# A change to a kernel

A Trainium2 kernel in Tile. Each change is traced through the code before it is run; then its result is given, and at the end why.

## The inputs

The reference program's inputs, by name, type and shape:

~~~text
x: float32 [4, 512, 256]
ctx_1024: float32 [4, 512, 256]
L0_xattn_Wq: float32 [256, 32]
L0_xattn_bq: float32 [32]
L0_xattn_Wk: float32 [256, 32]
L0_xattn_bk: float32 [32]
L0_xattn_Wv: float32 [256, 32]
L0_xattn_bv: float32 [32]
L0_xattn_Wo: float32 [32, 256]
L0_xattn_bo: float32 [256]
L0_ffn_ln_gamma: float32 [256]
L0_ffn_ln_beta: float32 [256]
L0_ffn_Wr: float32 [8, 256]
L0_ffn_W12: float32 [8, 2048, 256]
L0_ffn_W3: float32 [8, 256, 1024]
L1_xattn_Wq: float32 [256, 256]
L1_xattn_bq: float32 [256]
L1_xattn_Wkv: float32 [256, 512]
L1_xattn_bkv: float32 [512]
L1_xattn_Wout: float32 [256, 256]
L1_xattn_bout: float32 [256]
L1_ffn_gate_w: float32 [15, 256]
L1_ffn_fc1_w: float32 [15, 512, 256]
L1_ffn_fc1_b: float32 [15, 512]
L1_ffn_geglu_mult: float32 [15, 256]
L1_ffn_fc2_w: float32 [15, 256, 256]
L1_ffn_fc2_b: float32 [15, 256]
L1_ffn_s_fc1_w: float32 [1024, 256]
L1_ffn_s_fc1_b: float32 [1024]
L1_ffn_s_geglu_mult: float32 [512]
L1_ffn_s_fc2_w: float32 [256, 512]
L1_ffn_s_fc2_b: float32 [256]
~~~

## The kernel

This version passes the check below. Parts that the changes do not touch are left out, as marked.

~~~python
import math
from contextlib import ExitStack
import numpy as np
import concourse.bass as bass
import concourse.tile as tile
from concourse import mybir
from concourse.masks import make_identity, make_upper_triangular
from concourse._compat import with_exitstack
F32 = mybir.dt.float32
I32 = mybir.dt.int32
U32 = mybir.dt.uint32
AF = mybir.ActivationFunctionType
ALU = mybir.AluOpType
AX = mybir.AxisListType
ENG = mybir.EngineType
PSUM = bass.MemoryType.PSUM
DRAM = bass.MemoryType.DRAM
P = 128
B, S, D = 4, 512, 256
T = B * S
NT = T // P
TB = S // P
DC = D // P
EPS = 1e-5
ATTN = {
# ... lines 26 to 28 left out
PAIR = 2 * P
E0, K0, F0 = 8, 2, 1024
CAP = max(1, math.ceil(math.ceil(T * K0 * 1.25) / E0))
PAIRS0 = -(-CAP // PAIR)
REGION0 = PAIRS0 * PAIR
SLOTS = E0 * REGION0 + 2 * PAIR
EXTRA0 = T * K0 // PAIR - 1
CLAMP = 10000.0
NOWHERE = 1 << 24
E1, K1, F1 = 15, 3, 256
E1S = E1 + 2
FC = F1 // P
PAIRS1 = T // PAIR
EXTRA1 = T * K1 // PAIR - 1
ROW = D + 2
ALWAYS0, THEN0 = 9, (10, 11, 12, EXTRA0)
ALWAYS1, THEN1 = 15, (16, 17, 19, EXTRA1)
WROW = DC * 2 * F1 + 2 * FC
@with_exitstack
def decoder_kernel(ctx: ExitStack, tc: tile.TileContext, a: dict, out: bass.AP):
    nc = tc.nc
    const = ctx.enter_context(tc.tile_pool(name="const", bufs=1))
    small = ctx.enter_context(tc.tile_pool(name="small", bufs=4))
    dram = ctx.enter_context(tc.tile_pool(name="dram", bufs=1, space=DRAM))
    def after(ins, earlier, reason):
        for e in earlier:
            tc.add_manual_dep(
                ins, e.name,
                mybir.DependencyInfo(mybir.DependencyClass.Sync, mybir.DependencyReason.DATA),
                reason=reason,
            )
    x = [const.tile([P, TB, D], F32, name=f"x{b}") for b in range(B)]
    ctxT = [const.tile([P, DC, S], F32, name=f"ctxT{b}") for b in range(B)]
    def load(name, eng=None, pool=const, tag=None):
        src = a[name]
        t = pool.tile(list(src.shape), F32, name=tag or name, tag=tag or name)
        (eng or nc.sync).dma_start(t, src)
        return t
    def load_row(name, eng=None):
        src = a[name]
        t = const.tile([P, src.shape[1]], F32, name=name)
        (eng or nc.sync).dma_start(t, src.to_broadcast([P, src.shape[1]]))
        return t
    aw = {}
    def load_attention(L, names):
        for n in names:
            aw[L, n] = (load_row if n in ("bv", "bo") else load)(f"{n}{L}")
    nc.sync.dma_start(x[0], a["x"][0])
    load_attention(0, ("Wq", "bq", "mask", "bo"))
    nc.sync.dma_start(ctxT[0], a["ctxT"][0])
    load_attention(0, ("Wk", "bk", "Wv", "bv", "Wo"))
    for b in range(1, B):
        nc.sync.dma_start(x[b], a["x"][b])
        inputs = nc.sync.dma_start(ctxT[b], a["ctxT"][b]).ins
    load_attention(1, ("Wq", "Wk", "Wv", "bq", "bk", "mask", "bv", "Wo", "bo"))
    affine0 = load("affine0")
    wr0 = load("WrT0")
    mult1 = load("mult1")
    gw = load("gateT")
    fc2b = load("fc2b")
    ident = const.tile([P, P], F32, name="ident")
    make_identity(nc, ident)
    upper = const.tile([P, P], F32, name="upper")
    make_upper_triangular(nc, upper, 1.0, diag=False)
    ones = const.tile([P, P], F32, name="ones")
    nc.gpsimd.memset(ones, 1.0)
    def ramp(name, shape, pattern, base=0):
        t = const.tile([P, *shape], F32, name=name)
        nc.gpsimd.iota(t, pattern=pattern, base=base, channel_multiplier=0, allow_small_or_imprecise_dtypes=True)
        return t
    expert0 = ramp("expert0", (TB, K0, E0), [[0, TB], [0, K0], [1, E0]])
    slot0 = ramp("slot0", (TB, E0), [[0, TB], [REGION0, E0]])
    drop0 = ramp("drop0", (TB, E0), [[0, TB], [T - REGION0, E0]], SLOTS)
    token0 = const.tile([P, NT, K0], I32, name="token0")
    nc.gpsimd.iota(token0, pattern=[[P, NT], [T, K0]], base=0, channel_multiplier=1)
    expert1 = ramp("expert1", (TB, K1, E1), [[0, TB], [0, K1], [1, E1]])
    slot1 = ramp("slot1", (TB, E1), [[0, TB], [T, E1]])
    token1 = const.tile([P, NT, K1], I32, name="token1")
    nc.gpsimd.iota(token1, pattern=[[P, NT], [T, K1]], base=0, channel_multiplier=1)
    earlier = const.tile([P, E1, E1], F32, name="earlier")
    nc.gpsimd.memset(earlier, 1.0)
    nc.gpsimd.affine_select(
        out=earlier, in_=earlier, compare_op=ALU.is_gt, fill=0.0,
        base=0, pattern=[[1, E1], [-1, E1]], channel_multiplier=0,
    )
    slots = dram.tile([SLOTS + E0 * T, ROW], F32, name="slots")
    y0 = dram.tile([K0 * T, D], F32, name="y0")
    xs = dram.tile([E1 * T + 2 * PAIR, ROW], F32, name="xs")
    y1 = dram.tile([K1 * T, D], F32, name="y1")
    w2s = dram.tile([E1S, P, FC * D], F32, name="w2s")
    early = ExitStack()
    w0p = [early.enter_context(tc.tile_pool(name="w0p", bufs=1))]
    def load_w0(j, e):
        pool = w0p[j % 2]
        w12 = pool.tile([P, DC, 2 * F0], F32, name="w12", tag="w12")
        w3 = pool.tile([P, F0 // P, D], F32, name="w3", tag="w3")
        for t, src in ((w12, a["W12T"]), (w3, a["W3T"])):
            if not isinstance(e, int):
                src = src[bass.ds(e, 1)].rearrange("o p c n -> p (o c) n")
            else:
                src = src[e]
            nc.sync.dma_start(t, src)
        return w12, w3
    filling = ExitStack()
    zp = filling.enter_context(tc.tile_pool(name="fill", bufs=1))
    EB = 4
    empty = zp.tile([P, EB, ROW], F32, name="empty")
    nc.gpsimd.memset(empty, 0.0)
    nc.gpsimd.memset(empty[:, :, D : D + 1].bitcast(I32), NOWHERE)
    zero = zp.tile([P, EB * D], F32, name="zero")
    nc.gpsimd.memset(zero, 0.0)
    def fill(rows, n, src):
        done = []
        for r in range(0, n, EB * P):
            done.append(
                nc.sync.dma_start(rows[r : r + EB * P, :].rearrange("(p k) d -> p (k d)", p=P), src).ins
            )
            after(done[-1], [inputs], "loads first")
        return done
    zeros = fill(slots, SLOTS, empty.rearrange("p k d -> p (k d)"))
    zerosy = fill(y0, K0 * T, zero)
    zeros1 = fill(xs, E1 * T + 2 * PAIR, empty.rearrange("p k d -> p (k d)"))
    V, PEP = "beside", "TensorE"
    def layer_norm(i, apply, eng, twice=False):
        n = i.shape[1]
        mv = small.tile([P, n, 2], F32, name="mv", tag="mv")
        for k in range(n):
            yield V
            st = small.tile([P, 6], F32, name="st", tag="st")
            nc.vector.bn_stats(st, i[:, k, :])
            nc.vector.bn_aggr(mv[:, k, :], st)
        yield V
        ve = small.tile([P, n], F32, name="ve", tag="ve")
        if twice:
            nc.vector.tensor_scalar(ve, mv[:, :, 1], 1.0 + EPS, EPS * EPS, ALU.mult, ALU.add)
        else:
            nc.vector.tensor_scalar(ve, mv[:, :, 1], EPS, None, ALU.add)
        r = small.tile([P, n], F32, name="r", tag="r")
        nc.vector.tensor_scalar(r.bitcast(I32), ve.bitcast(I32), 1, None, ALU.logical_shift_right)
        nc.vector.tensor_scalar(r.bitcast(I32), r.bitcast(I32), -1.0, float(0x5F3759DF), ALU.mult, ALU.add)
        t = small.tile([P, n], F32, name="t", tag="t")
        for _ in range(3):
            eng.tensor_tensor(t, ve, r, ALU.mult)
            eng.tensor_tensor(t, t, r, ALU.mult)
            eng.tensor_scalar(t, t, -0.5, 1.5, ALU.mult, ALU.add)
            eng.tensor_tensor(r, r, t, ALU.mult)
        shift = small.tile([P, n], F32, name="shift", tag="shift")
        eng.tensor_tensor(shift, mv[:, :, 0], r, ALU.mult)
        eng.tensor_scalar(shift, shift, -1.0, None, ALU.mult)
        for k in range(n):
            yield V
            apply(k, r[:, k : k + 1], shift[:, k : k + 1])
    def scaled(o, pt, c):
        g, b = affine0[:, 0, c : c + 1], affine0[:, 1, c : c + 1]
        if c % 2 == 0:
            nc.vector.tensor_scalar(o, pt, g, b, ALU.mult, ALU.add)
        else:
            nc.scalar.activation(o, pt, AF.Identity, bias=b, scale=g)
    class Routing:
        def __init__(self, n, k, gate, expert, slot, token, rows, fills):
            self.n, self.k, self.gate, self.expert, self.slot = n, k, gate, expert, slot
            self.token, self.rows, self.fills = token, rows, fills
            self.past, self.puts, self.xT = {}, [], {}
    def route(f, b, pool, bank):
        n, K, first = f.n, f.k, f is ffn0
        rows = pool.tile([P, TB, K, ROW], F32, name="rows", tag="rows")
        def apply(k, scale, shift):
            nc.scalar.activation(
                rows[:, k, :, :D], x[b][:, k, :].unsqueeze(1).to_broadcast([P, K, D]), AF.Identity,
                bias=shift, scale=scale,
            )
        yield from layer_norm(x[b], apply, nc.gpsimd if b < B - 1 else nc.vector, twice=first)
        nc.gpsimd.tensor_copy(rows[:, :, :, D], f.token[:, b * TB : (b + 1) * TB, :].bitcast(F32))
        xT = f.xT[b]
        for c in range(DC):
            yield PEP
            pt = bank([P, S])
            for k in range(TB):
                nc.tensor.transpose(pt[:, k * P : (k + 1) * P], rows[:, k, 0, c * P : (c + 1) * P], ident)
            if first:
                scaled(xT[:, c, :], pt, c)
            else:
                (nc.vector.tensor_copy if c == 0 else nc.scalar.copy)(xT[:, c, :], pt)
        logits = pool.tile([P, TB, n], F32, name="logits", tag="logits")
# ... lines 213 to 228 left out
        m = small.tile([P, TB], F32, name="sm_max", tag="sm_max")
        nc.vector.tensor_reduce(m, logits, AX.X, ALU.max)
        ex = pool.tile([P, TB, n], F32, name="ex", tag="ex")
# ... lines 232 to 234 left out
        top = pool.tile([P, TB, 8], F32, name="top", tag="top")
        index = pool.tile([P, TB, 8], U32, name="index", tag="index")
# ... lines 237 to 242 left out
        number = small.tile([P, TB, K], F32, name="number", tag="number")
        nc.vector.tensor_copy(number, index[:, :, :K])
        chosen = pool.tile([P, TB, K, n], F32, name="chosen", tag="chosen")
# ... lines 246 to 248 left out
        picked = pool.tile([P, TB, n], F32, name="picked", tag="picked")
        nc.vector.tensor_reduce(picked, chosen.rearrange("p t k e -> p t e k"), AX.X, ALU.add)
        past = pool.tile([P, TB + 1, n], F32, name="past", tag="past", bufs=2)
# ... lines 252 to 259 left out
        total = small.tile([P, TB], F32, name="sm_sum", tag="sm_sum")
        nc.vector.tensor_reduce(total, ex, AX.X, ALU.add)
        if first:
            nc.vector.tensor_scalar(total, total, 1e-12, None, ALU.add)
        nc.vector.reciprocal(total, total)
        weight = rows[:, :, :, D + 1]
        nc.vector.tensor_tensor(
            weight, top[:, :, :K], total.unsqueeze(2).to_broadcast([P, TB, K]), ALU.mult
        )
        if not first:
            yield V
            s = small.tile([P, TB], F32, name="top_sum", tag="top_sum")
            nc.vector.tensor_reduce(s, weight, AX.X, ALU.add)
            nc.vector.tensor_scalar(s, s, 1e-20, None, ALU.add)
            nc.vector.reciprocal(s, s)
            nc.vector.tensor_tensor(weight, weight, s.unsqueeze(2).to_broadcast([P, TB, K]), ALU.mult)
            by = pool.tile([P, TB, K, n], F32, name="by", tag="by")
# ... lines 277 to 279 left out
            comb = pool.tile([P, TB, n + 1], F32, name="comb", tag="comb")
# ... lines 281 to 289 left out
        place = pool.tile([P, TB, n], F32, name="place", tag="place")
# ... lines 291 to 301 left out
        at = small.tile([P, TB, K], F32, name="at", tag="at")
        nc.vector.tensor_reduce(at, chosen, AX.X, ALU.add)
        put = pool.tile([P, TB, K], I32, name="put", tag="put")
        nc.vector.tensor_copy(put, at)
        for k in range(TB):
            yield V
            for j in range(K):
                ins = nc.gpsimd.indirect_dma_start(
                    out=f.rows,
                    out_offset=bass.IndirectOffsetOnAxis(ap=put[:, k, j : j + 1], axis=0),
                    in_=rows[:, k, j, :],
                    in_offset=None,
                ).ins
                after(ins, f.fills, "empty rows under the rows")
                group = "puts" if first else "puts1"
                tc.declare_no_dep(ins, group=group, reason="disjoint rows")
                tc.add_to_no_dep_group(group, ins)
                f.puts.append(ins)
        if not first:
            yield PEP
            pc = bank([P, S])
# ... lines 323 to 327 left out
    def extras(f, pool, bank, pairs, count):
# ... lines 329 to 331 left out
        def tile(*shape):
            tile.n += 1
            return pool.tile([1, *shape], F32, name=f"extras{tile.n}")
        tile.n = 0
        steps, no, named, rows = tile(n, pairs - 1), tile(count, n), tile(count, n), tile(n)
        def ramp1(t, pattern, base=0):
            nc.gpsimd.iota(t, pattern=pattern, base=base, channel_multiplier=0, allow_small_or_imprecise_dtypes=True)
        ramp1(steps, [[0, n], [PAIR, pairs - 1]], PAIR)
        ramp1(no, [[1, count], [0, n]])
        ramp1(named, [[0, count], [1, n]])
        ramp1(rows, [[pairs, n]], 1 - empty)
        held = tile(n)
        nc.vector.tensor_copy(held, number[:1])
# ... lines 345 to 358 left out
        nc.vector.tensor_tensor(one, one, other, ALU.mult)
        nc.vector.tensor_tensor(rows, rows, start, ALU.subtract)
        nc.vector.tensor_tensor(no, no, rows.unsqueeze(1).to_broadcast([1, count, n]), ALU.add)
        nc.vector.tensor_tensor(no, no, one, ALU.mult)
        nc.vector.tensor_tensor(named, named, one, ALU.mult)
        of, at = tile(count), tile(count)
        nc.vector.tensor_reduce(of, named, AX.X, ALU.add)
        nc.vector.tensor_reduce(at, no, AX.X, ALU.add)
        nc.vector.tensor_scalar(at, at, float(empty), None, ALU.add)
        whole = pool.tile([1, 2 * count + 1], I32, name="whole")
        nc.vector.tensor_copy(whole[:, :count], of)
        nc.vector.tensor_copy(whole[:, count : 2 * count], at)
        nc.vector.tensor_copy(whole[:, 2 * count :], end[:, n - 1 : n])
        return whole[:, 2 * count :], whole[:, :count], whole[:, count : 2 * count]
    def pipeline(always, then, how_many, fetch, turn, hidden, output):
        def run(lo, hi):
            for p in range(lo - 2, hi + 1):
                if lo <= p + 2 < hi:
                    fetch(p + 2)
                if lo <= p + 1 < hi:
                    turn(p + 1)
                if lo <= p < hi:
                    hidden(p)
                if lo <= p - 1 < hi:
                    output(p - 1)
        with tc.manual_schedule(engines={ENG.PE, ENG.DVE, ENG.Activation}):
            needed = how_many()
            run(0, always)
            with ExitStack() as open_:
                lo = always
                for hi in then:
                    open_.enter_context(tc.If(needed > lo))
                    run(lo, hi)
                    lo = hi
    LEAD = 11
    def attention(L, begin, behind):
        p = ATTN[L]
        H, HD, G, STEP, HELP = p["H"], p["HD"], p["G"], p["STEP"], p["HELP"]
        W = {n: aw[L, n] for n in ("Wq", "Wk", "Wv", "Wo", "bq", "bk", "bv", "bo", "mask")}
        shared = L == 0
        VR = HD + 1
        pools = ExitStack()
        ap = pools.enter_context(tc.tile_pool(name=f"at{L}", bufs=2))
        wp = pools.enter_context(tc.tile_pool(name=f"atw{L}", bufs=3))
        ps_sc = pools.enter_context(tc.tile_pool(name=f"ps_sc{L}", bufs=6, space=PSUM))
        ps_av = pools.enter_context(tc.tile_pool(name=f"ps_av{L}", bufs=1, space=PSUM))
        ps_m = pools.enter_context(tc.tile_pool(name=f"ps_m{L}", bufs=1, space=PSUM))
        negmax = []
        for s in range(2):
            t = ap.tile([P, TB, P], F32, name=f"negmax{s}", bufs=1)
            nc.gpsimd.memset(t, 0.0)
            negmax.append(t)
        vs = []
        for i in range(2):
            v = ap.tile([P, TB, H * 32], F32, name=f"v{i}", bufs=1)
# ... lines 414 to 420 left out
            else:
                nc.gpsimd.memset(r[:, :, HD : HD + 1], 1.0)
            vs.append(v)
        banks[0] = lambda shape: ps_m.tile(shape, F32, name="bank", tag="misc")
        xnT, q, k, qa, av, o, oT = {}, {}, {}, {}, {}, {}, {}
        going = []
        def normalize(b):
            yield from begin(b)
            xn = ap.tile([P, TB, D], F32, name="xn", tag="xn", bufs=1)
            xnT[b] = (xn, ap.tile([P, DC, S], F32, name="xnT", tag="xnT"))
            def apply(k, scale, shift):
                nc.scalar.activation(xn[:, k, :], x[b][:, k, :], AF.Identity, bias=shift, scale=scale)
            yield from layer_norm(x[b], apply, nc.gpsimd if b else nc.vector)
            yield V
            nc.gpsimd.tensor_tensor(x[b], x[b], W["bo"].unsqueeze(1).to_broadcast([P, TB, D]), ALU.add)
        def turn(b, c):
            xn, t = xnT[b]
            pt = ps_m.tile([P, S], F32, name="pt", tag="misc")
            for i in range(TB):
                nc.tensor.transpose(pt[:, i * P : (i + 1) * P], xn[:, i, c * P : (c + 1) * P], ident)
            nc.scalar.copy(t[:, c, :], pt)
        def values(b, half):
# ... lines 443 to 445 left out
            pv = ps_m.tile([P, len(kts), n], F32, name="pv", tag="misc")
# ... lines 447 to 470 left out
        def project(b, g, n):
            rhs = xnT[b][1] if n == "q" else ctxT[b]
            pp = ps_m.tile([P, S], F32, name="pp", tag="misc")
# ... lines 474 to 478 left out
            for s in range(2):
                if n == "k" and shared and s:
                    k[b, g, s] = k[b, g, 0]
                    continue
                t = wp.tile([P, S], F32, name=n + "T", tag=n + "T", bufs=4)
                one = n == "k" and shared
                nc.scalar.activation(
                    t, pp, AF.Identity, bias=W["b" + n][:, 2 * g + s : 2 * g + s + 1],
# ... lines 487 to 489 left out
        def maximum(u, i, j2):
# ... lines 491 to 493 left out
            sc = ps_sc.tile([P, S], F32, name="sc", tag="sc")
# ... lines 495 to 502 left out
        def helper(u):
            b, g, s = u
            pt = ps_m.tile([P, S], F32, name="ptm", tag="misc")
            for qt in range(TB):
                nc.tensor.transpose(pt[:, qt * P : (qt + 1) * P], negmax[s][:, qt, :], ident)
            t = wp.tile([P, S], F32, name="qa", tag="qa", bufs=2)
            nc.vector.tensor_tensor(t, pt, q.pop(u), ALU.add)
            qa[u] = t
        es = {}
        def exponential(u, i, j2):
            kt, jj = divmod(i, 2)
            j = 2 * jj + j2
            sc = ps_sc.tile([P, S], F32, name="sct", tag="sc")
            nc.tensor.matmul(
                sc, k[u][32 * j : 32 * j + 32, kt * P : (kt + 1) * P], qa[u][32 * j : 32 * j + 32, :],
                start=True, stop=True,
            )
            t = wp.tile([P, S], F32, name="es", tag="es", bufs=12)
            nc.scalar.activation(t, sc, AF.Exp, scale=p["scale"])
            es[u, kt, j] = t
        def weigh(u, kt):
            b, g, s = u
            first, last = (s == 0, s == 1) if shared else (True, True)
            if kt == 0 and first:
                av[b, g] = ps_av.tile([P, S], F32, name="av", tag="av")
            for j in range(4):
                h = 32 * (8 * g + 2 * j + s)
                nc.tensor.matmul(
                    av[b, g][32 * j : 32 * j + 32, :], vs[b % 2][:, kt, h : h + 32],
                    es[u, kt, j],
                    start=(first and kt == 0), stop=(last and kt == TB - 1),
                )
        def divide(u):
            b, g, s = u
            avs = wp.tile([P, S], F32, name="avs", tag="avs", bufs=2)
            nc.scalar.copy(avs, av[b, g])
            def rest():
                pa = ps_m.tile([P, TB, P], F32, name="pa", tag="misc")
# ... lines 541 to 545 left out
                rec = small.tile([P, TB * 4, n], F32, name="rec", tag="rec")
                nc.vector.reciprocal(rec, r[:, :, :, HD])
                if (b not in o):
                    o[b] = ap.tile([P, TB, H * HD], F32, name="o", tag="o")
# ... lines 550 to 554 left out
                else:
# ... lines 556 to 560 left out
                    )
            return rest
        KO = min(P, H * HD)
        def turn_back(b, c):
            pt = ps_m.tile([P, S], F32, name="po_t", tag="misc")
            for qt in range(TB):
                nc.tensor.transpose(pt[:KO, qt * P : (qt + 1) * P], o[b][:, qt, c * KO : (c + 1) * KO], ident)
            if c == 0:
                oT[b] = ap.tile([P, G, S], F32, name="oT", tag="oT")
            nc.scalar.copy(oT[b][:KO, c, :], pt[:KO, :])
        def output(b, half):
            po = ps_m.tile([P, 2, D], F32, name="po", tag="misc")
            for i in range(2):
                qt = 2 * half + i
                for c in range(G):
                    nc.tensor.matmul(
                        po[:, i, :], oT[b][:KO, c, qt * P : (qt + 1) * P], W["Wo"][:KO, c, :],
                        start=(c == 0), stop=(c == G - 1),
                    )
            xs = x[b][:, 2 * half : 2 * half + 2, :]
            nc.vector.tensor_tensor(xs, po, xs, ALU.add)
            if half == 1:
                work = behind(b)
                kind = next(work, None)
                if kind:
                    going.append([work, kind])
        units = [(b, g, s) for b in range(B) for g in range(G) for s in range(2)]
        N = len(units)
        U = 2 * G
        starts, rest, tasks = {}, {}, []
        def task(lo, hi, f, *needs):
            tasks.append((lo, hi, f, needs))
            return tasks[-1]
        rests = {}
        for n, u in enumerate(units):
            task(8 * n - 4, 8 * n - 1, lambda u=u: helper(u))
            if not shared or u[2] == 1:
                rests[u] = task(8 * n + 10, 8 * n + 15, lambda u=u: rest.pop(u)())
        for b in range(B):
            at = 8 * U * b - LEAD
            starts[at - 26] = [lambda b=b: normalize(b)]
            turned = [task(at - 14, at - 6, lambda b=b, c=c: turn(b, c)) for c in range(DC)]
            for g in range(G):
                at = 8 * (U * b + 2 * g) - LEAD
                task(at - 5, at - 1, lambda b=b, g=g: project(b, g, "k"))
                task(at - 5, at - 1, lambda b=b, g=g: project(b, g, "q"), *turned)
            at = 8 * U * b
            for half in range(1 if shared else 2):
                task(at - 10, at + 2, lambda b=b, half=half: values(b, half))
            end = at + 8 * U
            back = [
                task(end + 2, end + 14, lambda b=b, c=c: turn_back(b, c), *[r for u, r in rests.items() if u[0] == b])
                for c in range(G)
            ]
            for half in range(2):
                task(end + 2, end + 18 + half, lambda b=b, half=half: output(b, half), *back)
        def choose(t, pending):
            able = [w for w in pending if w[0] <= t and not any(y in pending for y in w[3])]
            return min(able, key=lambda w: w[1], default=None)
        def meets(t, pending, every):
            pending = list(pending)
            while pending:
                one = choose(t, pending) if every or t % 2 == 0 else None
                if one:
                    pending.remove(one)
                if any(w[1] <= t for w in pending):
                    return False
                t += 1
            return True
        steps, t, pending = {}, min(w[0] for w in tasks), list(tasks)
        while pending:
            near = [y for y in pending if y[0] < t + 24]
            if t % 2 == 0 or not meets(t + 1, near, False):
                one = choose(t, pending)
                if one:
                    pending.remove(one)
                    steps[t] = one[2]
            assert not any(w[1] <= t for w in pending), (L, t)
            t += 1
        t, last = min(min(steps), min(starts)), max(max(steps), 8 * N + 12)
        with tc.manual_schedule(engines={ENG.PE, ENG.DVE, ENG.Activation}):
            while t <= last or (going and L == 0):
                for j2 in range(2):
                    n, i = divmod(t + LEAD, 8)
# ... lines 645 to 649 left out
                n, i = divmod(t - 3, 8)
                if 0 <= n < N and i % 2 == 0:
                    u = units[n]
                    weigh(u, i // 2)
                    if i == 6 and (not shared or u[2] == 1):
                        rest[u] = divide(u)
                free = t not in steps
                if not free:
                    steps[t]()
                for start in starts.get(t, []):
                    work = start()
                    going.append([work, next(work)])
                for w in list(going):
                    for _ in range(2):
                        if w[1] == PEP:
                            if not free:
                                break
                            free = False
                        w[1] = next(w[0], None)
                        if w[1] is None:
                            going.remove(w)
                            break
                t += 1
        pools.close()
        return [w[0] for w in going]
    def nothing(*_):
        return iter(())
    banks = [None]
    def bank(shape):
        return banks[0](shape)
    ffn0 = Routing(E0, K0, wr0, expert0, slot0, token0, slots, zeros)
    ffn1 = Routing(E1, K1, gw, expert1, slot1, token1, xs, zeros1)
    list0 = const.tile([1, 2 * EXTRA0 + 1], I32, name="list0")
    routing = ExitStack()
    mr0 = routing.enter_context(tc.tile_pool(name="m0r", bufs=2))
    for b in range(B):
        ffn0.xT[b] = None
    def behind0(b):
        ffn0.xT[b] = mr0.tile([P, DC, S], F32, name="xT0", tag="xT0", bufs=1)
        return route(ffn0, b, mr0, bank)
    attention(0, nothing, behind0)
    adds0 = []
    with ExitStack() as first:
        NF = F0 // P
        ps_h = first.enter_context(tc.tile_pool(name="ps_h", bufs=2, space=PSUM))
        ps_y = first.enter_context(tc.tile_pool(name="ps_y", bufs=2, space=PSUM))
        ps_t = first.enter_context(tc.tile_pool(name="ps_t", bufs=2, space=PSUM))
        with tc.tile_pool(name="m0l", bufs=1) as ml:
            how_many0, expert_of, rows_of = extras(
                ffn0, ml, lambda shape: ps_t.tile(shape, F32, name="number", tag="prt"), PAIRS0, EXTRA0
            )
            nc.vector.tensor_copy(list0[:, :EXTRA0], expert_of)
            nc.vector.tensor_copy(list0[:, EXTRA0 : 2 * EXTRA0], rows_of)
            nc.vector.tensor_copy(list0[:, 2 * EXTRA0 :], how_many0)
        routing.close()
        filling.close()
        w0p.append(first.enter_context(tc.tile_pool(name="w0q", bufs=1)))
        mw = first.enter_context(tc.tile_pool(name="m0w", bufs=2))
        w0, rows0, rT0, hT0 = {}, {}, {}, {}
        scaled_w2 = []
        def scale_w2(e):
            t = mw.tile([P, FC, D], F32, name="w2r", tag="w2r")
            nc.sync.dma_start(t, a["fc2T"][e])
            o = mw.tile([P, FC, D], F32, name="w2o", tag="w2o")
            for f in range(FC):
                nc.scalar.mul(o[:, f, :], t[:, f, :], mult1[:, e, f : f + 1])
            nc.sync.dma_start(w2s[e], o.rearrange("p f d -> p (f d)"))
        pairs0 = slots.rearrange("(n s p) d -> n p s d", s=2, p=P)
        def fetch0(j):
            rows0[j] = mw.tile([P, 2, ROW], F32, name="rows0", tag="rows0", bufs=4)
            i = j - E0
            if i < 0:
                src = pairs0[j * PAIRS0]
            else:
                r = nc.sync.value_load(list0[0:1, EXTRA0 + i : EXTRA0 + i + 1], min_val=0, max_val=E0 * PAIRS0)
                src = pairs0[bass.ds(r, 1)].rearrange("o p s d -> p (o s) d")
            after(nc.sync.dma_start(rows0[j], src).ins, ffn0.puts, "rows in the slots")
            if i < 0:
                w0[j] = load_w0(j, j)
            else:
                w0[j] = load_w0(j, nc.sync.value_load(list0[0:1, i : i + 1], min_val=0, max_val=E0 - 1))
        def turn0(j):
            pt = ps_t.tile([P, DC, PAIR], F32, name="prt", tag="prt")
            for c in range(DC):
                for i in range(2):
                    nc.tensor.transpose(
                        pt[:, c, i * P : (i + 1) * P], rows0[j][:, i, c * P : (c + 1) * P], ident
                    )
            rT0[j] = mw.tile([P, DC, PAIR], F32, name="rT0", tag="rT0")
            for c in range(DC):
                scaled(rT0[j][:, c, :], pt[:, c, :], c)
        def hidden0(j):
            rT, w12 = rT0.pop(j), w0[j][0]
            hT0[j] = mw.tile([P, NF, PAIR], F32, name="hT", tag="hT")
            for f in range(NF):
                pg = ps_h.tile([P, PAIR], F32, name="pg", tag="pg")
                pu = ps_h.tile([P, PAIR], F32, name="pu", tag="pu")
                for ph, col in ((pg, f * P), (pu, F0 + f * P)):
                    for c in range(DC):
                        nc.tensor.matmul(
                            ph, w12[:, c, col : col + P], rT[:, c, :], start=(c == 0), stop=(c == DC - 1)
                        )
                sg = mw.tile([P, PAIR], F32, name="sg", tag="sg")
                nc.scalar.activation(sg, pg, AF.Silu)
                nc.vector.tensor_tensor(hT0[j][:, f, :], pu, sg, ALU.mult)
            for _ in range(2 if j == 0 else 1):
                if len(scaled_w2) < E1S:
                    scale_w2(len(scaled_w2))
                    scaled_w2.append(j)
        def output0(j):
            hT, (_, w3), rows = hT0.pop(j), w0.pop(j), rows0.pop(j)
            for i in range(2):
                py = ps_y.tile([P, D], F32, name="py", tag="py")
                for f in range(NF):
                    nc.tensor.matmul(
                        py, hT[:, f, i * P : (i + 1) * P], w3[:, f, :], start=(f == 0), stop=(f == NF - 1)
                    )
                ysb = mw.tile([P, D], F32, name="ysb", tag="ysb", bufs=6)
                nc.scalar.mul(ysb, py, rows[:, i, D + 1 : D + 2])
                ins = nc.gpsimd.indirect_dma_start(
                    out=y0,
                    out_offset=bass.IndirectOffsetOnAxis(ap=rows[:, i, D : D + 1].bitcast(I32), axis=0),
                    in_=ysb,
                    in_offset=None,
                    bounds_check=K0 * T - 1,
                    oob_is_err=False,
                ).ins
                after(ins, zerosy, "zeros under the results")
                tc.declare_no_dep(ins, group="results0", reason="disjoint rows")
                tc.add_to_no_dep_group("results0", ins)
                adds0.append(ins)
        pipeline(
            E0 + ALWAYS0, [E0 + h for h in THEN0],
            lambda: nc.values_load(list0[0:1, 2 * EXTRA0 :], min_val=0, max_val=EXTRA0) + E0,
            fetch0, turn0, hidden0, output0,
        )
    early.close()
    m1 = ExitStack()
    mr1 = m1.enter_context(tc.tile_pool(name="m1r", bufs=1))
    for b in range(B):
        ffn1.xT[b] = mr1.tile([P, DC, S], F32, name=f"xT1_{b}")
    combT = mr1.tile([E1 + 1, T], F32, name="combT")
    with tc.tile_pool(name="m0y", bufs=2) as my:
        def combine(b):
            yrs = []
            for k in range(K0):
                yr = my.tile([P, TB, D], F32, name="yr0", tag="yr0")
                r = k * T + b * S
                read = nc.sync.dma_start(yr, y0[r : r + S, :].rearrange("(k p) d -> p k d", p=P))
                after(read.ins, adds0, "all results")
                yrs.append(yr)
            for yr in yrs:
                yield V
                (nc.gpsimd if b else nc.vector).tensor_tensor(x[b], x[b], yr, ALU.add)
        left = attention(1, combine, lambda b: route(ffn1, b, mr1, bank))
    mp = m1.enter_context(tc.tile_pool(name="m1p", bufs=1))
    ps1 = m1.enter_context(tc.tile_pool(name="ps1", bufs=2, space=PSUM))
    banks[0] = lambda shape: ps1.tile(shape, F32, name="bank", tag="pt")
    def weights(e, tag, bufs):
        w = mp.tile([P, WROW], F32, name=tag, tag=tag, bufs=bufs)
        w2 = mp.tile([P, FC * D], F32, name=tag + "2", tag=tag + "2", bufs=bufs)
        if isinstance(e, int):
            nc.sync.dma_start(w, a["w1p"][e])
            nc.sync.dma_start(w2, w2s[e])
        else:
            nc.sync.dma_start(w, a["w1p"][bass.ds(e, 1)].rearrange("o p n -> p (o n)"))
            nc.sync.dma_start(w2, w2s[bass.ds(e, 1)].rearrange("o p n -> p (o n)"))
        w1 = w[:, : DC * 2 * F1].rearrange("p (c n) -> p c n", c=DC)
        return w1, w2.rearrange("p (c n) -> p c n", c=FC), w[:, DC * 2 * F1 :]
    def hidden(aT, w1, b1, rhs, n):
        for f in range(FC):
            pg = ps1.tile([P, S], F32, name="pg1", tag="pg")
            pv = ps1.tile([P, S], F32, name="pv1", tag="pv")
            for ph, col in ((pg, F1 + f * P), (pv, f * P)):
                for c in range(DC):
                    nc.tensor.matmul(
                        ph[:, :n], w1[:, c, col : col + P], rhs[:, c, :],
                        start=(c == 0), stop=(c == DC - 1),
                    )
            gl = mp.tile([P, S], F32, name="gl", tag="gl", bufs=2)
            nc.scalar.activation(gl[:, :n], pg[:, :n], AF.Gelu, bias=b1[:, FC + f : FC + f + 1])
            nc.vector.scalar_tensor_tensor(
                aT[:, f, :], pv[:, :n], b1[:, f : f + 1], gl[:, :n], ALU.add, ALU.mult
            )
            yield PEP
    both = [weights(E1 + i, f"ws{i}", 1) for i in range(2)]
    def shared_expert(b):
        aTs = []
        for i, (w1, w2, b1) in enumerate(both):
            aT = mp.tile([P, FC, S], F32, name=f"aTs{i}", tag=f"aTs{i}", bufs=1)
            yield from hidden(aT, w1, b1, ffn1.xT[b], S)
            aTs.append((aT, w2))
        for k in range(TB):
            py = ps1.tile([P, D], F32, name="py1", tag="py")
            for i, (aT, w2) in enumerate(aTs):
                for f in range(FC):
                    nc.tensor.matmul(
                        py, aT[:, f, k * P : (k + 1) * P], w2[:, f, :],
                        start=(i == 0 and f == 0), stop=(i == 1 and f == FC - 1),
                    )
            nc.vector.tensor_tensor(x[b][:, k, :], py, x[b][:, k, :], ALU.add)
            yield PEP
    def biases(b):
        for k in range(TB):
            t = b * TB + k
            pb = ps1.tile([P, D], F32, name="pb", tag="py")
            nc.tensor.matmul(pb, combT[:, t * P : (t + 1) * P], fc2b, start=True, stop=True)
            nc.vector.tensor_tensor(x[b][:, k, :], pb, x[b][:, k, :], ALU.add)
    def others():
        for b in range(B - 1):
            yield from shared_expert(b)
            biases(b)
    first, second = others(), (4, 0, 1, 0, 2, 0)
    with tc.manual_schedule(engines={ENG.PE, ENG.DVE, ENG.Activation}):
        between = iter(second)
        for work in left:
            for kind in work:
                if kind == PEP:
                    for _ in range(next(between, 0)):
                        next(first, None)
        with tc.tile_pool(name="m1l", bufs=1) as ml:
            how_many1, expert_of, rows_of = extras(ffn1, ml, bank, PAIRS1, EXTRA1)
            list1 = mr1.tile([1, 2 * EXTRA1 + 1], I32, name="list1")
# ... lines 873 to 875 left out
        for _ in first:
# ... lines 877 to 879 left out
    def fetch1(p):
        rows1s[p] = mp.tile([P, 2, ROW], F32, name="rows1", tag="rows1", bufs=5)
        if p < E1:
            w1s[p] = weights(p, "wp", 3)
            src = pairs1[p * PAIRS1]
        else:
            i = p - E1
            e = nc.sync.value_load(list1[0:1, i : i + 1], min_val=0, max_val=E1 - 1)
            w1s[p] = weights(e, "wp", 3)
            r = nc.sync.value_load(list1[0:1, EXTRA1 + i : EXTRA1 + i + 1], min_val=0, max_val=E1 * PAIRS1)
            src = pairs1[bass.ds(r, 1)].rearrange("o p s d -> p (o s) d")
        after(nc.sync.dma_start(rows1s[p], src).ins, ffn1.puts, "rows in their places")
    def turn1(p):
        pt = ps1.tile([P, DC, PAIR], F32, name="ptp", tag="pt")
        for c in range(DC):
            for i in range(2):
                nc.tensor.transpose(
                    pt[:, c, i * P : (i + 1) * P], rows1s[p][:, i, c * P : (c + 1) * P], ident
                )
        rTs[p] = mp.tile([P, DC, PAIR], F32, name="rTp", tag="rTp", bufs=2)
        nc.vector.tensor_copy(rTs[p], pt)
    def hidden1(p):
        w1, _, b1 = w1s[p]
        aT1s[p] = mp.tile([P, FC, PAIR], F32, name="aTp", tag="aTp", bufs=2)
        for _ in hidden(aT1s[p], w1, b1, rTs.pop(p), PAIR):
            pass
    adds = []
    def output1(p):
        aT, (_, w2, _), rows = aT1s.pop(p), w1s.pop(p), rows1s.pop(p)
        py = ps1.tile([P, 2, D], F32, name="pyp", tag="py")
        ysb = mp.tile([P, 2, D], F32, name="ysb1", tag="ysb1", bufs=4)
        for i in range(2):
            for f in range(FC):
                nc.tensor.matmul(
                    py[:, i, :], aT[:, f, i * P : (i + 1) * P], w2[:, f, :],
                    start=(f == 0), stop=(f == FC - 1),
                )
        for i in range(2):
            nc.scalar.mul(ysb[:, i, :], py[:, i, :], rows[:, i, D + 1 : D + 2])
            ins = nc.gpsimd.indirect_dma_start(
                out=y1,
                out_offset=bass.IndirectOffsetOnAxis(ap=rows[:, i, D : D + 1].bitcast(I32), axis=0),
                in_=ysb[:, i, :],
                in_offset=None,
                bounds_check=K1 * T - 1,
                oob_is_err=False,
            ).ins
            tc.declare_no_dep(ins, group="results1", reason="disjoint rows")
            tc.add_to_no_dep_group("results1", ins)
            adds.append(ins)
    pipeline(
        E1 + ALWAYS1, [E1 + h for h in THEN1],
        lambda: nc.values_load(list1[0:1, 2 * EXTRA1 :], min_val=0, max_val=EXTRA1) + E1,
        fetch1, turn1, hidden1, output1,
    )
    for _ in shared_expert(B - 1):
        pass
    biases(B - 1)
    for b in range(B):
        for k in range(K1):
            yr = mp.tile([P, TB, D], F32, name="yr1", tag="yr1", bufs=3)
            r = k * T + b * S
            read = nc.sync.dma_start(yr, y1[r : r + S, :].rearrange("(k p) d -> p k d", p=P))
            after(read.ins, adds, "all results")
            nc.vector.tensor_tensor(x[b], x[b], yr, ALU.add)
        nc.sync.dma_start(out[b], x[b])
    m1.close()
def _chunks(w, L):
    p = ATTN[L]
    w = w.reshape(-1, p["G"], 4, 2 * p["HD"])
    o = np.zeros((w.shape[0], p["G"], 4, 32), np.float32)
    o[:, :, :, : 2 * p["HD"]] = w
    return o.reshape(w.shape[0], -1)
def _units(v, L, helper):
    p = ATTN[L]
    o = np.zeros((p["G"], 2, 4, 32), np.float32)
    v = v.reshape(p["G"], 4, 2, p["HD"])
    for s in range(2):
        for r in (0, 1) if L == 0 and helper else (s,):
            o[:, s, :, r * p["STEP"] : r * p["STEP"] + p["HD"]] = v[:, :, r]
        o[:, s, :, p["HELP"][s]] = helper
    return np.ascontiguousarray(o.reshape(-1, P).T)
def _rows(w):
    return np.ascontiguousarray(w.reshape(-1, P, w.shape[1]).transpose(1, 0, 2))
# ... lines 964 to 966 left out
    def tokens(v):
        return np.ascontiguousarray(v.reshape(B, TB, P, D).transpose(0, 2, 1, 3))
# ... lines 969 to 1003 left out
    def parts(v, n):
        return v.reshape(E1S, -1, P, n).transpose(0, 2, 1, 3).reshape(E1S, P, -1)
# ... lines 1006 to 1011 left out
def kernel(**inputs):
    import concourse.bacc as bacc
    from concourse.bass_utils import run_bass_kernel_spmd
    nc = bacc.Bacc("TRN2", target_bir_lowering=False, num_devices=1)
    host = {f"in_{k}_dram": v for k, v in _arrays(inputs).items()}
    a = {k[3:-5]: nc.dram_tensor(k, v.shape, F32, kind="ExternalInput").ap() for k, v in host.items()}
    out = nc.dram_tensor("out_0_dram", (B, P, TB, D), F32, kind="ExternalOutput").ap()
    with tile.TileContext(nc) as tc:
        decoder_kernel(tc, a, out)
    r = run_bass_kernel_spmd(nc, [host], core_ids=[0])
    got = np.asarray(r.results[0]["out_0_dram"])
    return np.ascontiguousarray(got.transpose(0, 2, 1, 3).reshape(B, S, D))
~~~

## The check

Each version is built for the chip and then run in the instruction-level simulator with its race detector on. The run must end, and the outputs must be finite and agree with the reference within bounds. A version can fail by a data race, a semaphore race, a deadlock, NaN or inf, wrong values, a read of memory that it has not written, or a refusal by the build. The simulator fills memory that was never written with NaN and refuses most reads of bytes that still belong to an earlier tile. Tile gives a tile its slot at its first write; tiles of one tag take their slots in the order in which the code first writes them, while other ready work may be reordered; a deadlock over slots is found when the kernel is built. The race detector takes semaphore waits and drains, with what follows from them, as order. Queue order serves between TensorE's matmuls and transposes, except in the row-tile case below; on another engine it does not order a compute instruction's write after an earlier compute instruction's read, whatever the distance. It also counts as data races, when nothing orders them, two engines on one PSUM bank and 32-partition quadrant, reads included; two matmuls from different row tiles of one tiling mode into one bank and quadrant; and two Pool instructions in which different Q7 cores both read or both write the same 16 partitions, the cores being counted from each operand's start partition. A wait on an engine's compute instruction covers its earlier compute instructions. Most reads of SBUF or PSUM bytes last written under another tensor's name are refused, padding included.

## Change 1, to the kernel above

~~~diff
--- before.py
+++ after.py
@@ -371,8 +371,12 @@
         nc.vector.tensor_copy(whole[:, 2 * count :], end[:, n - 1 : n])
         return whole[:, 2 * count :], whole[:, :count], whole[:, count : 2 * count]
     def pipeline(always, then, how_many, fetch, turn, hidden, output):
+        needed = None
         def run(lo, hi):
+            nonlocal needed
             for p in range(lo - 2, hi + 1):
+                if needed is None and p == hi - 3:
+                    needed = how_many()
                 if lo <= p + 2 < hi:
                     fetch(p + 2)
                 if lo <= p + 1 < hi:
@@ -381,8 +385,7 @@
                     hidden(p)
                 if lo <= p - 1 < hi:
                     output(p - 1)
-        with tc.manual_schedule(engines={ENG.PE, ENG.DVE, ENG.Activation}):
-            needed = how_many()
+        with tc.manual_schedule(engines={ENG.PE, ENG.DVE, ENG.Activation, ENG.SP}):
             run(0, always)
             with ExitStack() as open_:
                 lo = always
@@ -706,14 +709,19 @@
         w0p.append(first.enter_context(tc.tile_pool(name="w0q", bufs=1)))
         mw = first.enter_context(tc.tile_pool(name="m0w", bufs=2))
         w0, rows0, rT0, hT0 = {}, {}, {}, {}
-        scaled_w2 = []
-        def scale_w2(e):
-            t = mw.tile([P, FC, D], F32, name="w2r", tag="w2r")
-            nc.sync.dma_start(t, a["fc2T"][e])
-            o = mw.tile([P, FC, D], F32, name="w2o", tag="w2o")
-            for f in range(FC):
-                nc.scalar.mul(o[:, f, :], t[:, f, :], mult1[:, e, f : f + 1])
-            nc.sync.dma_start(w2s[e], o.rearrange("p f d -> p (f d)"))
+        w2r = {}
+        def load_w2(j):
+            for e in (0, 1) if j == 0 else (j + 1,):
+                if e < E1S:
+                    w2r[e] = mw.tile([P, FC, D], F32, name="w2r", tag="w2r", bufs=3)
+                    nc.sync.dma_start(w2r[e], a["fc2T"][e])
+        def scale_w2():
+            for e in list(w2r):
+                t = w2r.pop(e)
+                o = mw.tile([P, FC, D], F32, name="w2o", tag="w2o")
+                for f in range(FC):
+                    nc.scalar.mul(o[:, f, :], t[:, f, :], mult1[:, e, f : f + 1])
+                nc.sync.dma_start(w2s[e], o.rearrange("p f d -> p (f d)"))
         pairs0 = slots.rearrange("(n s p) d -> n p s d", s=2, p=P)
         def fetch0(j):
             rows0[j] = mw.tile([P, 2, ROW], F32, name="rows0", tag="rows0", bufs=4)
@@ -724,6 +732,7 @@
                 r = nc.sync.value_load(list0[0:1, EXTRA0 + i : EXTRA0 + i + 1], min_val=0, max_val=E0 * PAIRS0)
                 src = pairs0[bass.ds(r, 1)].rearrange("o p s d -> p (o s) d")
             after(nc.sync.dma_start(rows0[j], src).ins, ffn0.puts, "rows in the slots")
+            load_w2(j)
             if i < 0:
                 w0[j] = load_w0(j, j)
             else:
@@ -752,10 +761,7 @@
                 sg = mw.tile([P, PAIR], F32, name="sg", tag="sg")
                 nc.scalar.activation(sg, pg, AF.Silu)
                 nc.vector.tensor_tensor(hT0[j][:, f, :], pu, sg, ALU.mult)
-            for _ in range(2 if j == 0 else 1):
-                if len(scaled_w2) < E1S:
-                    scale_w2(len(scaled_w2))
-                    scaled_w2.append(j)
+            scale_w2()
         def output0(j):
             hT, (_, w3), rows = hT0.pop(j), w0.pop(j), rows0.pop(j)
             for i in range(2):
~~~

### Trace

1. The hunks, in order.
- `pipeline`: `needed` starts as None and `how_many()` moves inside `run`, to the trip `p == hi - 3`. It touches `list0` and `list1` through `values_load`.
- `manual_schedule` gains `ENG.SP`, so the `nc.sync` instructions of both pipelines keep the written order.
- `scale_w2(e)` splits into `load_w2(j)` (tag `w2r`, now `bufs=3`, SP load) and `scale_w2()` (ACT multiplies into `w2o`, still `bufs=2` from `mw`, and an SP store to `w2s`).
- `fetch0` calls `load_w2(j)` between the load of `rows0[j]` and `load_w0`.
- `hidden0` ends with one `scale_w2()`, which drains every entry of `w2r`.

2. The moved `how_many`. For the first pipeline the opening call is `run(0, 17)`, since E0 + ALWAYS0 = 8 + 9; `hi - 3` is 14, inside the range -2 to 17. For the second it is `run(0, 30)` with the trip at 27. Both happen before `tc.If(needed > lo)`, and `list0` and `list1` are passed in already declared. `lines 873 to 875` are left out, so the filling of `list1` is not visible; the diff does not alter it. The later runs find `needed` set. This closes at the line `if needed is None and p == hi - 3`.

3. Coverage of the expert indices. `load_w2(0)` gives e = 0, 1; j = 1 gives 2; j = 15 gives 16; j = 16 gives 17, refused by `e < E1S` with E1S = 17. All 17 loads fall in the unconditional run, and each hidden call pops what is present. Every row of `w2s` would get a store.

4. Space. One extra `w2r` slot is FC * D * 4 = 2 * 256 * 4 = 2048 bytes per partition. The growth is small and the full total cannot be formed from the printed lines. The operands are unchanged in kind: a DMA from DRAM into SBUF, and `nc.scalar.mul` with a [P, 1] scale from `mult1`. Nothing illegal appears.

5. What does `list(w2r)` hold at the first hidden call? The loop of `run` by hand:
- p = -2: `fetch(0)` puts e = 0, 1.
- p = -1: `fetch(1)` puts e = 2; then `turn(0)`.
- p = 0: `fetch(2)` puts e = 3; then `turn(1)`, then `hidden(0)`.

So `hidden0(0)` scales four entries, 0 to 3, rather than the two of the version before. In the middle, `hidden0(p)` finds only e = p + 3. The first trip is the exceptional one.

6. The `w2r` slots on that trip. Tiles 0, 1, 2 take the three slots. Tile 3 is first written in `fetch0(2)` and needs tile 0's slot, which the ACT multiplies of e = 0 in `hidden0(0)` release. SP waits there; does ACT reach those multiplies without SP? `hidden0(0)` needs `w0[0]`, from `fetch0(0)`, and `rT0[0]`, which `turn0(0)` makes from `rows0[0]`, also from `fetch0(0)`, which is earlier on SP. `turn0(1)` needs `rows0[1]`, also earlier. So ACT gets to e = 0, tile 3 gets its slot, and this suspicion closes.

7. The `w2o` slots on that trip. `hidden0(0)` writes `o` for e = 0, 1, 2, 3 with two slots. The tile for e = 2 reuses e = 0's slot, so its first `nc.scalar.mul(o[:, f, :], ...)` has to follow the read by `nc.sync.dma_start(w2s[0], ...)`. Where is that store on SP? It is written in `hidden0(0)`, after all of `fetch0(2)`. With `ENG.SP` in `manual_schedule`, the written SP order is:
- `rows0[2]`, `w2r[3]`, then the `w12` and `w3` loads of j = 2, then the store of e = 0.

8. What do the `load_w0(2, 2)` loads wait for? `pool = w0p[j % 2]` gives pool 0, and both pools have `bufs=1`. The earlier holder is `w0[0]`. `w12` is free once `hidden0(0)`'s matmuls finish, which need only the Silu and multiply within that call, ahead of the scaling. `w3` is free only after `output0(0)`'s matmuls have read it: `py, hT[...], w3[:, f, :]`. The Trainium skill's page on DMA says that a semaphore wait is performed by the issuing sequencer before dispatch, so the later store cannot be issued past the held load in SP's fixed order.

9. Can PE reach `output0(0)` while ACT is held at e = 2? `output(p - 1)` for tile 0 runs at p = 1, after `turn0(2)` and `hidden0(1)` in PE order. `turn0(2)` needs `rows0[2]`, already loaded, and a `prt` slot from `turn0(0)`, already drained. `hidden0(1)` has NF = 1024 / 128 = 8 trips with `pg` and `pu` at `bufs=2`. Trips f = 0 and f = 1 fit in fresh or freed banks. Trip f = 2 needs the `pg` of f = 0, released by `nc.scalar.activation(sg, pg, AF.Silu)` in `hidden0(1)`.

That Silu is on ACT, written after the whole `scale_w2()` of `hidden0(0)`, and ACT is also in `manual_schedule`. It stands behind the held multiply of e = 2. Thus PE stops at f = 2 and `output0(0)` is not reached.

10. The cycle closes:
- ACT multiply of e = 2 waits for the SP store of e = 0.
- That store is behind SP's `w3` load of j = 2.
- The `w3` load waits for `output0(0)` on PE.
- `output0(0)` is behind `hidden0(1)`'s trip f = 2 on PE.
- That trip waits for an ACT Silu behind the multiply of e = 2.

Every link is a slot count or a fixed engine order, so no timing avoids it. In the previous version SP was outside the manual set and the store could be placed ahead of the held load.

11. The remaining place: the second pipeline with SP fixed. `fetch1(p + 2)` takes a `wp` slot of three, held by p - 1, and released by `output1(p - 1)`. Its loads for p - 1, p and p + 1 precede it on SP. `turn1(p + 1)`, `hidden1(p)` and `output1(p - 1)` need nothing later on SP; there is no SP store in this pipeline. `rows1` with five slots waits only for p - 3. No cycle here.

12. Weighing. Indices, coverage, count placement and the second pipeline hold. The `w2r` reuse drains, but the `w2o` reuse in the first hidden call forms a closed wait among ACT, SP and PE, certain on every schedule that keeps the written orders. No data race or wrong value is met before it. The forecast is a deadlock over slots, most likely found while the kernel is built.

Verdict before the run: it deadlocks (chance of passing: 4 in 100).

### Result

The version deadlocked.

~~~text
DeadlockException: Deadlock detected!
Tile w2o_2508 (needed by I-2509, InstActivation from kernel.py::723) is waiting for a slot of tag 'w2o' (without tag= or offset=, a tile's tag is its name) of pool 'm0w' (bufs=2); all of that tag's slots are held by w2o_2500, w2o_2504.
Tile pg_2551 (needed by I-2553, InstMatmult from kernel.py::758) is waiting for a slot of tag 'pg' (without tag= or offset=, a tile's tag is its name) of pool 'ps_h' (bufs=2); all of that tag's slots are held by pg_2533, pg_2542.
Tile w3_2416 (needed by I-2418, InstDMACopy from kernel.py::130) is waiting for a slot of tag 'w3' (without tag= or offset=, a tile's tag is its name) of pool 'w0p' (bufs=1); all of that tag's slots are held by w3_2392.
If the tiles on a line above must be live at the same time, raise bufs= for their tag or give some of them another tag.
  line 1025, in kernel: with tile.TileContext(nc) as tc:
~~~

## Trying a fix

Steps 5 to 10 found this. w2o_2508 is the `o` of e = 2 in `hidden0(0)`; w3_2416 is the j = 2 load, behind w3_2392 of j = 0; pg_2551 is trip f = 2 of `hidden0(1)`. The repair must restore two scalings there.

~~~diff
--- before.py
+++ after.py
@@ -716,6 +716,6 @@
                     w2r[e] = mw.tile([P, FC, D], F32, name="w2r", tag="w2r", bufs=3)
                     nc.sync.dma_start(w2r[e], a["fc2T"][e])
-        def scale_w2():
-            for e in list(w2r):
+        def scale_w2(j):
+            for e in [e for e in w2r if e <= j + 1]:
                 t = w2r.pop(e)
                 o = mw.tile([P, FC, D], F32, name="w2o", tag="w2o")
@@ -762,5 +762,5 @@
                 nc.scalar.activation(sg, pg, AF.Silu)
                 nc.vector.tensor_tensor(hT0[j][:, f, :], pu, sg, ALU.mult)
-            scale_w2()
+            scale_w2(j)
         def output0(j):
             hT, (_, w3), rows = hT0.pop(j), w0.pop(j), rows0.pop(j)
~~~

`hidden0(0)` now fills only two `w2o` slots. The multiply of e = 2 follows the Silus of `hidden0(1)`, so PE reaches `output0(0)` and its two fresh `py` tiles, frees `w3`, and SP passes to the store of e = 0. Later calls wait for stores two calls back. With three `w2r` slots, the load of e = j + 1 needs e = j - 2, scaled in `hidden0(j - 3)`. The remaining risk is the moved count or fixed SP order around the conditional runs. Chance of passing: 82 in 100.

The patched version passed the check.

The run confirms that two scalings in `hidden0(0)` break the wait, with `ENG.SP` listed and the count moved; it was not made on a chip. The patch cures the fault and keeps the early loads, giving up the early scaling of every e from 2 on: `hidden0(j)` for j above 0 now scales e = j + 1, where the change scaled e = j + 3. "The repair must" is too strong: by the code, four `w2o` slots would break it too. "`hidden0(j - 3)`" fails at j = 2: e = 0 is scaled in `hidden0(0)`. "Two calls back" fails at `hidden0(1)`: its multiply of e = 2 waits for the store of e = 0, written one call back.

## Why change 1 failed

The rule, slots per tag together with a fixed order on each listed engine, comes from the code and the message: a store that frees a slot may not stand behind a load whose wait can end only after the slot's next writer has run. Here `output0(0)` needed Silus that stood behind that writer on ACT; in the patched version they stand ahead of it. Before the change the first call scaled two tiles and each later call at most one, and SP was not listed, so its stores could be placed ahead of held loads.

On a chip. The build stops while the instructions are being ordered, so no program exists and nothing reaches a chip.

The trace in hindsight. The forecast was right. Steps 5 to 10 decided it, and the message names the same three tags. One detail of step 11 is false: `output1(p - 1)` releases the `wp2` slot, while the `wp` slot, which holds `w1` and `b1`, is last read by `hidden1(p - 1)`; its finding does not change. Step 4 formed no space total; the patched version keeps the three `w2r` slots, 6144 bytes per partition, and passes. Step 2 left `lines 873 to 875` unseen, and the cycle does not depend on them. Step 11's finding on the second pipeline was not tested by the failing build, which stopped in the first; the patched version keeps that pipeline with `ENG.SP` listed and passes.

To carry over. When an engine that issues both loads and stores is added to a manual schedule, check that no store which frees a slot stands behind a load whose wait can end only after the slot's next writer has run. Count how many tiles a drain-all helper takes on its first call, after the prefetch has run ahead, against the tag's `bufs`.
